# A change to a kernel

A Trainium2 kernel in raw Bass. Each change is traced through the code before it is run; then its result is given, and at the end why.

## The inputs

From the reference program:

~~~python
kernel_name = 'mk_hybrid_d1_jaxref_r8_591ad9'
~~~

The reference program's inputs, by name, type and shape:

~~~text
L0_attn_a_hidden_states: float32 [8, 512, 128]
L0_attn_a_ln_weight: float32 [128]
L0_attn_a_ln_bias: float32 [128]
L0_attn_a_k_weight: float32 [512, 128]
L0_attn_a_q_weight: float32 [512, 128]
L0_attn_a_bias: float32 [128]
L0_attn_b_w_qkv: float32 [384, 128]
L0_attn_b_w_out: float32 [128, 128]
L0_ffn_gate_w: float32 [128, 8]
L0_ffn_gate_b: float32 [8]
L0_ffn_w1: float32 [8, 128, 512]
L0_ffn_b1: float32 [8, 512]
L0_ffn_w2: float32 [8, 512, 128]
L0_ffn_b2: float32 [8, 128]
L0_ffn_ws1: float32 [128, 512]
L0_ffn_bs1: float32 [512]
L0_ffn_ws2: float32 [512, 128]
L0_ffn_bs2: float32 [128]
~~~

## The kernel

This version passes the check below. Parts that the changes do not touch are left out, as marked.

~~~python
from contextlib import ExitStack
import numpy as np
import concourse.bass as bass
from concourse import mybir
ALU = mybir.AluOpType
ACT = mybir.ActivationFunctionType
F32 = mybir.dt.float32
F16 = mybir.dt.float16
BF16 = mybir.dt.bfloat16
U32 = mybir.dt.uint32
I32 = mybir.dt.int32
AX = mybir.AxisListType
RMAX = bass.bass_isa.ReduceOp.max
P = 128
LN_EPS = 1e-5
HEADS, HEAD_DIM = 16, 8
E = 8
# ... lines 18 to 28 left out
RS_TILES = 2
RU = RS_TILES * P
RING = 6
TERMS = ((0, 0), (0, 1), (0, 2), (1, 0), (1, 1), (2, 0))
def wait(engine, semaphore, value):
    if isinstance(value, int) and value <= 0:
# ... lines 35 to 104 left out
def build(nc, x_in, ln_w, ln_b, k_w, q_w, a_bias, w_qkv, w_out, gate_w, gate_b,
          w1, b1, w2, b2, ws1, bs1, ws2, bs2, out):
    B, S, D = x_in.shape
    NG = B * S // GT
    NT = NG * TPG
    TOK = NT * P
    assert D == P and S == GT
    REGION = TOK + RU
    UNITS = (2 * TOK + E * (RU - 1)) // RU
    TABLE = -(-UNITS // 4) * 4
    SPARE = UNITS - 2 * TOK // RU
    HT = NT // 2
    PADS = E + SPARE
# ... lines 118 to 131 left out
    assert FULL_UNITS >= RING
    WE = (E + 1) * HB * P
    KB = len(TERMS) * (E + 1)
    routed = nc.dram_tensor("routed_rows", [E * REGION + SPARE * RU, ROW // 2], I32).ap()
    results = nc.dram_tensor("expert_results", [2 * TOK + PADS * RU, D], F32).ap()
    ctx = ExitStack()
    with ctx:
# ... lines 139 to 172 left out
        onesb, before = sb("onesb", [P, P], BF16), sb("before", [P, P], BF16)
# ... lines 174 to 203 left out
        pad_zeros = sb("pad_zeros", [P, P], I32)
        pad_tails = sb("pad_tails", [P, PADS, RS_TILES, 2], I32)
# ... lines 206 to 210 left out
        assert carved[0] <= YS_AT + (E + 8) * RS_TILES * ROW // 2
        LOW = carve([2, RS_TILES, D])
        carved[0] = YS_AT + (E + 8) * RS_TILES * ROW // 2
# ... lines 214 to 251 left out
        XT2 = carve([RING * RU]).bitcast(F16).rearrange("p (u c t) -> p u c t", u=RING, c=2)
        YT = RR[:].rearrange("p k n -> p (k n)")[:, 0:RING * RU].rearrange("p (u r d) -> p u r d", u=RING, r=RS_TILES)
        HH3 = HHF.rearrange("p r n -> p (r n)")[:, 0:3 * HB * RU].rearrange("p (u n) -> p u n", u=3)
        HL3 = HLF.rearrange("p r n -> p (r n)")[:, 0:3 * HB * RU].rearrange("p (u n) -> p u n", u=3)
        DG = sb("DG", [P, RING, RS_TILES, 2], U32)
# ... lines 257 to 280 left out
        def down_out(k):
            return PC[k % 2][:].rearrange("p (r c d) -> p r c d", r=RS_TILES, c=2)
# ... lines 283 to 290 left out
        for layer in range(2):
# ... lines 292 to 319 left out
        def turns(layer, k):
            return layer * (-(-(UNITS - k) // RING))
# ... lines 322 to 329 left out
            return used(ring, part, slot) + n + 1
        names = """x_first x_second kw_loaded small_loaded w1_loaded w2_loaded consts_made
            scales_made peak_made amax_made amax_reduced gate_split bias_scaled w_hi w_split
            k_squares k_prepared k_rs k_normed setup_t wot_copied pool_passed sp_passed act_passed dve_passed
            bn_done stat_step var_ready root_ready xn_done
            yt_a ysq_a norm_a qt_a bias_added
            s_ready u_ready r_ready
            at_ready sq_ready p3_ready s6_ready p9_ready o_ready ss_ready rx_ready
            xh_ready xl_ready xt_ready gate_ready route_step pm_ready counts_ready places_ready
            gap_ready th_ready routed_out_ready rows_ready
            cb_parts cbt_ready b2_loaded b2_steps scattered0 scattered1 scattered2 scattered3
            h1_ready hh_ready hl_ready y_ready y_copied y_turned
            table_step table_ready pads_made pads_stored
            xt_turned0 xt_turned1 xt_turned2 xt_turned3 xt_turned4 xt_turned5
            tail_loaded0 tail_loaded1 tail_loaded2 tail_loaded3 tail_loaded4 tail_loaded5
            rh_ready gelu_done rhh_ready rhl_ready ro_ready low_made out_done
            result_stored0 result_stored1 result_stored2 result_stored3 result_stored4 result_stored5
            yg_loaded0 yg_loaded1 x_moe1 x_moe
            l_xt l_q_ready l_kv_ready l_qe l_ke l_qf l_kf l_vf
            l_state l_kvm l_out l_nrm l_rnr l_ot l_fin ones_made stored
            aggr_done eps_added root_made shift_made l_xn g_xn""".split()
        s = {n: sem(n) for n in names}
        CHOOSE_STEPS, ROUTE_STEPS = 11, 17
        GATE_STEPS = 5
        CONSTS, SCALE_STEPS, TABLE_STEPS, SMALL = 39, 10, 10, 10
        def roots(norm):
            return norm + 2
        xt_turned = [s[f"xt_turned{i}"] for i in range(RING)]
        tail_loaded = [s[f"tail_loaded{i}"] for i in range(RING)]
        yg_loaded = [s[f"yg_loaded{i}"] for i in range(2)]
        scattered = [s[f"scattered{i}"] for i in range(4)]
        result_stored = [s[f"result_stored{i}"] for i in range(RING)]
        def angles_done(engine, n, h, k):
            engine.wait_ge(a_read[k % 2], read("A", "score", k % 2, 2 * h + k // 2))
        def z_slot(n):
            at = (n + NA - CHUNKS + 1) % NA
            return big[:, at * 1024:(at + 1) * 1024]
        def weight_part(c):
            return slice(c % (CHUNKS // 2) * 2 * WE // CHUNKS, (c % (CHUNKS // 2) + 1) * 2 * WE // CHUNKS)
        x_view = x_in.rearrange("b (p t) d -> p b t d", p=P)
        out_view = out.rearrange("b (p t) d -> p b t d", p=P)
        results_view = results[0:2 * TOK, :].rearrange("(g p n) d -> p g (n d)", p=P, n=2 * TPG)
        def table_values(engine_type, table, stride):
            def values(u, n):
                _, found = nc.values_load_multi_w_load_instructions(
                    table[0:1, bass.ds(u, n)], [engine_type], min_val=0, max_val=(E - 1) * stride,
                    skip_runtime_bounds_check_because="the table's experts are clamped")
                return found
            return values
        block = ctx.enter_context(nc.Block())
        @block.sync
        def _(sp):
            grouped = X[:].rearrange("p (g t) d -> p g t d", t=TPG)
            for half, name in enumerate(("x_first", "x_second")):
                mine = slice(half * NG // 2, (half + 1) * NG // 2)
                sp.dma_start(grouped[:, mine, :, :], x_view[:, mine, :, :]).then_inc(s[name], 16)
            sp.dma_start(KW[:], k_w.rearrange("(b p) d -> p b d", p=P)).then_inc(s["kw_loaded"], 16)
            small = [(LNW[:], ln_w.unsqueeze(1)), (LNB[:], ln_b.unsqueeze(1)),
                     (ABIAS[:], a_bias.partition_broadcast(P)), (GB[:], gate_b.partition_broadcast(P)),
                     (GWT[:], gate_w), (QW[:], q_w.rearrange("(b p) d -> p b d", p=P)),
                     (WQKV[:], w_qkv.rearrange("(b p) d -> p b d", p=P)), (WO[:], w_out),
                     (B1R[0:E * HB, :], b1.rearrange("e (h p) -> (e h) p", p=P)),
                     (B1R[E * HB:(E + 1) * HB, :], bs1.rearrange("(h p) -> h p", p=P)),
                     ]
            for dst, src in small:
                sp.dma_start(dst, src).then_inc(s["small_loaded"], 16)
            assert len(small) == SMALL
            sp.dma_start(w1_stage[:, 0:E * HB * P].rearrange("p (e n) -> p e n", e=E),
                         w1.rearrange("e d n -> d e n")).then_inc(s["w1_loaded"], 16)
            sp.dma_start(w1_stage[:, E * HB * P:WE], ws1).then_inc(s["w1_loaded"], 16)
            sp.dma_start(w2_stage[:, 0:E * HB * P].rearrange("p (e h d) -> p e h d", e=E, h=HB),
                         w2.rearrange("e (h p) d -> p e h d", p=P)).then_inc(s["w2_loaded"], 16)
            sp.dma_start(w2_stage[:, E * HB * P:WE].rearrange("p (h d) -> p h d", h=HB),
                         ws2.rearrange("(h p) d -> p h d", p=P)).then_inc(s["w2_loaded"], 16)
            for i in range(len(TERMS)):
                at = i * (E + 1)
                sp.dma_start(B2A[at:at + E, :], b2).then_inc(s["b2_loaded"], 16)
                sp.dma_start(B2A[at + E:at + E + 1, :],
                             bs2.rearrange("(a d) -> a d", a=1)).then_inc(s["b2_loaded"], 16)
            row_at = [sp.alloc_register(f"row_at{k}") for k in range(RING)]
            for layer in range(2):
                def store_pad(row, n):
                    tiles = routed[bass.ds(row, RU), :].rearrange("(r p) n -> p r n", p=P)
                    zeros = pad_zeros[:].unsqueeze(1).to_broadcast([P, RS_TILES, P])
                    sp.dma_start(tiles[:, :, 0:P], zeros).then_inc(s["pads_stored"], 16)
                    sp.dma_start(tiles[:, :, P:ROW // 2], pad_tails[:, n, :, :]).then_inc(s["pads_stored"], 16)
                if layer == 0:
                    sp.wait_ge(s["pads_made"], 3)
                    for t in range(SPARE):
                        store_pad(E * REGION + t * RU, E + t)
                sp.wait_ge(s["table_ready"], layer + 1)
                for k in range(4):
                    sp.wait_ge(scattered[k], 16 * 2 * TPG * (NG // 4 * layer + 1))
                def pads():
                    for e in range(E):
                        store_pad(sp.value_load(PADI[0:1, e:e + 1], min_val=0, max_val=E * REGION - RU), e)
                def all_rows_stored():
                    sp.wait_ge(s["pads_stored"], 32 * (E * (layer + 1) + SPARE))
                    for k in range(4):
                        sp.wait_ge(scattered[k], 16 * 2 * TPG * (NG // 4) * (layer + 1))
                def first_row(k):
                    return sp.snap(row_at[k], min_val=0, max_val=E * REGION + (SPARE - 1) * RU)
                def load_rows(u, h, k):
                    wait(sp, s["rh_ready"], layer * UNITS + u - RING + 1)
                    settle(sp, s["sp_passed"])
                    sp.reg_load(row_at[k], URI[0:1, bass.ds(u, 1)])
                    unit = routed[bass.ds(first_row(k), RU), :].bitcast(F16)
                    sp.dma_start_transpose(XT2[:, k, :, :], unit[:, 0:2 * P]).then_inc(xt_turned[k], 16)
                    if isinstance(u, int) and u == RING - 1:
                        pads()
                    if isinstance(u, int) and u == FULL_UNITS - 1:
                        all_rows_stored()
                def load_tail(u, h, k):
                    wait(sp, result_stored[k], 16 * RS_TILES * (turns(layer, k) + h))
                    sp.dma_start(DG[:, k, :, :].bitcast(I32),
                                 routed[bass.ds(first_row(k), RU), P:ROW // 2].rearrange(
                                     "(r p) n -> p r n", p=P)).then_inc(tail_loaded[k], 16)
                def load_results(g, passed=False):
                    for k in range(RING):
                        units = -(-(done_units(g) - k) // RING)
                        if not passed:
                            sp.wait_ge(result_stored[k], 16 * RS_TILES * (turns(layer, k) + units))
                    wait(sp, s["x_moe"], layer * NG + g - 1 if g > 1 else 0)
                    sp.dma_start(YG[:, g % 2, :], results_view[:, g, :]).then_inc(yg_loaded[g % 2], 16)
                def store(g):
                    sp.wait_ge(s["x_moe"], NG + 1 + g)
                    sp.dma_start(out_view[:, g, :, :], grouped[:, g, :, :]).then_inc(s["stored"], 16)
                early = {ADDED[g] + 2: g for g in range(NG) if ADDED[g] + 2 < UNITS}
                def early_results(u, h, k):
                    if not isinstance(u, int):
                        return
                    if u in early:
                        assert u - RING >= done_units(early[u]) - 1
                        load_results(early[u], passed=True)
                    for g in range(NG):
                        if layer and u == ADDED[g] + 6:
                            store(g)
                steps(sp, UNITS, RING, [(0, load_rows), (5, load_tail), (5, early_results)], until=LOOPED)
                for g in range(len(early), NG):
                    load_results(g)
            for g in range(NG):
                if ADDED[g] + 6 >= UNITS:
                    store(g)
            sp.wait_ge(s["stored"], 16 * NG)
        @block.gpsimd
        def _(pool):
            made = [0]
            def const(ins):
                made[0] += 1
                ins.then_inc(s["consts_made"], 1)
                pool.wait_ge(s["consts_made"], made[0])
            const(pool.memset(halfneg[:], -0.5))
            const(pool.memset(halfpi[:], HALF_PI))
            const(pool.memset(tiny[:], 1e-30))
            const(pool.memset(ident[:], 0.0))
            const(pool.affine_select(out=ident[:], in_=ident[:], compare_op=ALU.not_equal, fill=1.0,
                                     base=0, pattern=[[-1, P]], channel_multiplier=1))
            const(pool.tensor_copy(identh[:], ident[:]))
            const(pool.memset(onesf[:], 1.0))
            const(pool.memset(onesb[:], 1.0))
            const(pool.affine_select(out=before[:], in_=onesb[:], compare_op=ALU.is_gt, fill=0.0,
                                     base=0, pattern=[[1, P]], channel_multiplier=-1))
            heads = mask[:, 0:D].rearrange("p (h e) -> p h e", h=HEADS)
            const(pool.memset(mask[:], 1.0))
            for view, inner in ((heads, [[0, HEAD_DIM]]), (mask[:, D:D + HEADS], [])):
                const(pool.affine_select(out=view, in_=view, compare_op=ALU.is_ge, fill=0.0, base=0,
                                         pattern=[[-HEAD_DIM, HEADS]] + inner, channel_multiplier=1))
                const(pool.affine_select(out=view, in_=view, compare_op=ALU.is_ge, fill=0.0,
                                         base=HEAD_DIM - 1, pattern=[[HEAD_DIM, HEADS]] + inner,
                                         channel_multiplier=-1))
            const(pool.iota(iota_i[:, 0:E], pattern=[[1, E]], base=0, channel_multiplier=0))
            const(pool.tensor_copy(iota_e[:, 0, :], iota_i[:, 0:E]))
            const(pool.tensor_scalar(region_of[:], iota_e[:, 0, :], float(REGION), None, ALU.mult))
            const(pool.tensor_scalar(down_e[:, 0, :], iota_e[:, 0, :], -1.0, float(E), ALU.mult, ALU.add))
            const(pool.memset(jump_base[:], float(REGION)))
            const(pool.memset(jump_base[:, E - 1:SEGS - E:E], float(REGION - E * REGION)))
            const(pool.memset(STEP_TO[:], 1.0))
            const(pool.memset(STEP_TO[:, 0, E - 1:SEGS - E:E], float(1 - E)))
            const(pool.memset(LEVF[:], 0.0))
            const(pool.memset(TURN[:], 0.0))
            const(pool.iota(iota_i[:, 0:2], pattern=[[32, 2]], base=0, channel_multiplier=1))
            const(pool.tensor_copy(unit_at[:], iota_i[:, 0:2]))
            const(pool.memset(chain_on[:], 1.0))
            const(pool.memset(chain_on[:, :, 0:1], 0.0))
            const(pool.iota(iota_i[:], pattern=[[1, TABLE]], base=0, channel_multiplier=0))
            const(pool.tensor_copy(unit_no[:], iota_i[:]))
            const(pool.iota(dest[:], pattern=[[2 * GT, NG], [2, TPG], [1, 2]], base=0,
                            channel_multiplier=2 * TPG))
            const(pool.memset(CB[:], 1.0))
            const(pool.tensor_copy(identb[:], ident[:]))
            const(pool.memset(term_of[:], 1.0))
            const(pool.affine_select(out=term_of[:], in_=term_of[:], compare_op=ALU.is_ge, fill=0.0, base=0,
# ... lines 522 to 528 left out
            def power(dst, src, n):
                return pool.tensor_tensor(out=dst, in0=src, in1=halfneg[:].to_broadcast([P, n]), op=ALU.pow)
# ... lines 531 to 534 left out
            pool.memset(pad_zeros[:], 0).then_inc(s["pads_made"], 1)
            pool.memset(pad_tails[:], 0).then_inc(s["pads_made"], 1)
            pool.wait_ge(s["pads_made"], 2)
            pool.iota(pad_tails[:, :, :, 0:1], pattern=[[RU, PADS], [P, RS_TILES], [0, 1]], base=2 * TOK,
# ... lines 539 to 541 left out
            def add_bias(g, h, k):
                pool.wait_ge(s["xn_done"], g + 1)
                pool.tensor_tensor(out=X[:, bass.ds(g * TPG, TPG), :], in0=X[:, bass.ds(g * TPG, TPG), :],
                                   in1=ABIAS[:].unsqueeze(1).to_broadcast([P, TPG, D]),
# ... lines 546 to 562 left out
            for layer in range(2):
                def scatter(g, h, slot, tiles=range(TPG)):
                    pool.wait_ge(s["rows_ready"], layer * NG + g + 1)
                    settle(pool, s["pool_passed"])
                    for t in tiles:
# ... lines 568 to 571 left out
                def summed(n):
                    return "y_ready", layer * NG + n
# ... lines 574 to 605 left out
                def store_results(u, h, k):
# ... lines 607 to 609 left out
                    for r in range(RS_TILES):
# ... lines 611 to 613 left out
                def early_root(u, h, k):
                    if isinstance(u, int) and not layer:
# ... lines 616 to 618 left out
                if layer == 0:
                    pool.wait_ge(s["y_ready"], NG)
                    pool.memset(VF[:, :, :, D:D + 1], 1.0).then_inc(s["ones_made"], 1)
                steps(pool, UNITS, RING, [(0, store_results), (0, early_root)], until=LOOPED)
        @block.scalar
        def _(act):
# ... lines 625 to 700 left out
            for layer in range(2):
                def shared_gelu(n, h, k, early=False):
                    if isinstance(n, int) and n < EARLY and not early:
# ... lines 704 to 764 left out
                def gap(half):
                    act.wait_ge(s["gap_ready"], 2 * layer + half + 1)
                    tiles = slice(half * HT, (half + 1) * HT)
                    act.activation(TH[:, tiles], DD[:, tiles], ACT.Tanh, scale=0.5).then_inc(s["th_ready"], 1)
# ... lines 769 to 822 left out
                def later_gap(n, h, k):
                    if isinstance(n, int) and n == 6:
                        gap(1)
                def turn_gates(n, h, k):
# ... lines 827 to 830 left out
                    wait(act, s["y_ready"], layer * NG + g - 1)
                    act.activation(CT[:, slot, :, :].rearrange("p t c -> p (t c)"),
                                   PBk[slot][:].bitcast(BF16)[0:KB, 0:GT], ACT.Copy).then_inc(b_read[slot], 1)
                def copy_sums(n, h, k):
# ... lines 835 to 837 left out
                    act.wait_ge(s["y_ready"], layer * NG + g + 1)
# ... lines 839 to 850 left out
                def routed_low(u, h, k):
# ... lines 852 to 855 left out
                    for r in range(RS_TILES):
# ... lines 857 to 861 left out
                def early_normalise(u, h, k):
                    if isinstance(u, int) and not layer and 0 <= u - (UNITS - 4) < 2:
                        lin_normalise(u - (UNITS - 4))
                steps(act, UNITS, RING, [(4, routed_low, "no table"), (4, early_normalise, "no table"),
# ... lines 866 to 868 left out
        def _(pe):
# ... lines 870 to 918 left out
            for layer in range(2):
# ... lines 920 to 998 left out
                def shared_up(n, h, k, early=False):
                    if isinstance(n, int) and n < EARLY and not early:
# ... lines 1001 to 1070 left out
                def shared_down(n, h, k):
# ... lines 1072 to 1086 left out
                    last.then_inc(s["y_ready"], 1)
# ... lines 1088 to 1114 left out
                def routed_down(u, h, k, w_at):
# ... lines 1116 to 1119 left out
                    for r in range(RS_TILES):
# ... lines 1121 to 1132 left out
                steps(pe, UNITS, RING, [(0, routed_up), (3, routed_down)],
                      table_values(mybir.EngineType.PE, UW, HB * P))
        @block.vector
        def _(dve):
# ... lines 1137 to 1323 left out
            for layer in range(2):
# ... lines 1325 to 1334 left out
                def moments(g, norm):
                    n, tiles = norm_turn[norm, g], slice(g * TPG, (g + 1) * TPG)
# ... lines 1337 to 1342 left out
                    dve.tensor_scalar(VA[:, tiles], MV[:, tiles, 1], LN_EPS, None,
                                      ALU.add).then_inc(s["eps_added"], 1)
                def shift(g, norm):
                    n, tiles = norm_turn[norm, g], slice(g * TPG, (g + 1) * TPG)
                    dve.wait_ge(s["root_made"], n + 1)
                    dve.scalar_tensor_tensor(VB[:, tiles], MV[:, tiles, 0], -1.0, RS[:, tiles], ALU.mult,
# ... lines 1349 to 1379 left out
                def lin_divide(g):
# ... lines 1381 to 1389 left out
                    dve.tensor_tensor(OB2[:, k, :, :].rearrange("p t (n e) -> p t n e", n=HEADS),
                                      o[:, :, 0:D].rearrange("p t (n e) -> p t n e", n=HEADS),
                                      RNR[:, k, :, :].unsqueeze(3).to_broadcast([P, TPG, HEADS, HEAD_DIM]),
# ... lines 1393 to 1422 left out
                def logits(g, h, k, half):
                    n = layer * NG + g
                    dve.wait_ge(s["gate_ready"], n + 1)
                    dve.scalar_tensor_tensor(
                        LG[:, xg(g), :], PC[k][:, 0:TPG * E].rearrange("p (t e) -> p t e", t=TPG), INVG,
                        GB[:].unsqueeze(1).to_broadcast([P, TPG, E]), ALU.mult, ALU.add).then_inc(c_read[k], 1)
                def route_steps(half, before_these):
# ... lines 1430 to 1434 left out
                    def each(a, c):
                        return a[:, half * HT:(half + 1) * HT, c:c + 1].to_broadcast([P, HT, E])
                    return n, step, each
                def choose(half):
# ... lines 1439 to 1443 left out
                    down = down_e[:].to_broadcast([P, HT, E])
# ... lines 1445 to 1460 left out
                def place(half):
# ... lines 1462 to 1472 left out
                    tiles = counts[:, 0:HT * E].rearrange("p (t e) -> p e t", t=HT)
                    step(dve.tensor_copy(D1[:, :, 0], PADF[:] if half else region_of[:]),
                         dve.tensor_copy(D1[:, :, 1:HT], tiles[:, :, 0:HT - 1]))
# ... lines 1476 to 1478 left out
                    dve.tensor_tensor(PADF[:], EX[:, :, HT - 1], tiles[:, :, HT - 1],
# ... lines 1480 to 1484 left out
                    dve.wait_ge(places_read, places_free + 1)
                    if half == 0:
                        dve.tensor_tensor(LEVC[:, 0, :], PADF[:], region_of[:], ALU.subtract)
                        dve.scalar_tensor_tensor(LEVC[:, 1, :], PADF[:], float(RU - 1), region_of[:], ALU.add,
                                                 ALU.subtract)
                    else:
                        dve.scalar_tensor_tensor(LEVC[:, 2:LEVELS - 1, :],
                                                 EX[:, :, TPG:HT:TPG].rearrange("p e t -> p t e"), float(RU - 1),
                                                 region_of[:].unsqueeze(1).to_broadcast([P, LEVELS - 3, E]),
                                                 ALU.add, ALU.subtract)
                        dve.scalar_tensor_tensor(LEVC[:, LEVELS - 1, :], PADF[:], float(RU - 1), region_of[:],
                                                 ALU.add, ALU.subtract)
                    step(*[dve.tensor_tensor(SLT[:, c, :, :], PLACE, OH[:, c, :, :], ALU.mult)
                           for c in range(2)])
                    for c in range(2):
                        ins = dve.tensor_reduce(SLF[:, mine, c], SLT[:, c, :, :], AX.X, ALU.add)
                    ins.then_inc(s["routed_out_ready"], 1)
                    assert n[0] == done * ROUTE_STEPS, n[0]
                    dve.wait_ge(s["routed_out_ready"], done)
                def rows(g):
                    slot = g % 4
                    wait(dve, scattered[slot], 16 * 2 * TPG * (layer * (NG // 4) + g // 4))
                    settle(dve, s["dve_passed"])
                    dve.tensor_copy(XHL[:, slot, :, :, 0:2 * P], XR[:, xg(g), :].unsqueeze(2).to_broadcast(
                        [P, TPG, 2, 2 * P]))
                    dve.tensor_copy(XHL[:, slot, :, :, AT_DEST:AT_GATE].bitcast(I32),
                                    dest[:, xg(g), :].unsqueeze(3))
                    dve.tensor_scalar(XHL[:, slot, :, :, AT_GATE:ROW].bitcast(F32),
                                      GW[:, xg(g), :].unsqueeze(3), INV2, None, ALU.mult)
                    dve.tensor_copy(SLQ[:, slot, :, :], SLF[:, xg(g), :]).then_inc(s["rows_ready"], 1)
                def gate_parts(half):
                    done = [(2 * layer + half) * GATE_STEPS]
                    mine = slice(half * HT, (half + 1) * HT)
                    def step(ins):
                        done[0] += 1
                        ins.then_inc(s["cb_parts"], 1)
                        dve.wait_ge(s["cb_parts"], done[0])
                    def block(first, n):
                        at = first * (E + 1)
                        return CB6[:, mine, at:at + n * (E + 1)].rearrange("p t (c e) -> p t c e", c=n)
                    def times(a, n):
                        return a.unsqueeze(2).to_broadcast([P, HT, n, E + 1])
                    if half == 0:
                        wait(dve, s["cbt_ready"], layer * NG)
                    step(dve.tensor_copy(block(0, 3), times(CB[:, mine, :], 3)))
                    step(dve.tensor_tensor(CBR[:], CB[:, mine, :], CB6[:, mine, 0:E + 1], ALU.subtract))
                    step(dve.tensor_copy(block(3, 2), times(CBR[:], 2)))
                    step(dve.tensor_tensor(CBR[:], CBR[:], CB6[:, mine, 3 * (E + 1):4 * (E + 1)], ALU.subtract))
                    step(dve.tensor_copy(CB6[:, mine, 5 * (E + 1):KB], CBR[:]))
                    assert done[0] == (2 * layer + half + 1) * GATE_STEPS
                def shared_split(n, h, k, early=False):
                    if n < 2 and not early:
                        return
                    m, slot = layer * NA + n, k // 2
                    dve.wait_ge(a_read[k % 2], read("A", sp_, k % 2, 2 * h + k // 2))
                    g = 2 * h + k // 2
                    wait(dve, s["y_ready"], layer * NG + g - 1)
                    b = slice(2 * (k % 2), 2 * (k % 2) + 2)
                    hf = HF[:, k, :].rearrange("p (b t) -> p b t", b=2)
                    dve.tensor_scalar(HH[:, slot, b, :], hf, SH, None, ALU.mult).then_inc(s["hh_ready"], 1)
                    dve.wait_ge(s["hh_ready"], m + 1)
                    dve.scalar_tensor_tensor(HL[:, slot, b, :], hf, SH, HH[:, slot, b, :], ALU.mult,
                                             ALU.subtract).then_inc(s["hl_ready"], 1)
                def shared_add(n, h, k):
                    if k % 2 == 0:
                        return
                    g, slot = 2 * h + k // 2, k // 2
                    dve.wait_ge(s["y_turned"], layer * NG + g + 1)
                    dve.tensor_tensor(X[:, xg(g), :], PC[slot][:].rearrange("p (t d) -> p t d", t=TPG),
                                      X[:, xg(g), :], ALU.add).then_inc(c_read[slot], 1)
                def table():
                    n = [layer * TABLE_STEPS]
                    def step(*several):
                        n[0] += 1
                        several[-1].then_inc(s["table_step"], 1)
                        dve.wait_ge(s["table_step"], n[0])
                    one, few = slice(0, 1), slice(0, 32)
                    counts, shifted_ = LEVC[few], LEVI[few]
                    level = LEVF[few]
                    step(dve.tensor_copy(shifted_, counts))
                    step(dve.tensor_scalar(shifted_, shifted_, RU.bit_length() - 1, None, ALU.logical_shift_right))
                    step(dve.tensor_copy(level[:, E:].rearrange("p (l e) -> p l e", e=E), shifted_))
                    if layer:
                        dve.wait_ge(s["pads_stored"], 32 * (E * layer + SPARE))
                        for k in range(RING):
                            dve.wait_ge(result_stored[k], 16 * RS_TILES * turns(layer, k))
                    dve.tensor_copy(PADI[one], PADF[one])
                    step(dve.tensor_tensor(LEN[few], level[:, E:], level[:, 0:SEGS], ALU.subtract),
                         dve.tensor_tensor(CHOSEN[few, 0, 0, 0:SEGS - 1], level[:, 1:SEGS], level[:, E:SEGS + E - 1],
                                           ALU.subtract),
                         dve.tensor_scalar(CHOSEN[few, 0, 0, SEGS - 1:SEGS], level[:, SEGS + E - 1:], -1.0, None,
                                           ALU.mult))
                    step(dve.tensor_tensor_scan(CUM[few], onesf[few, 0:SEGS], LEN[few], 0.0, ALU.mult, ALU.add),
                         dve.scalar_tensor_tensor(STEP_TO[few, 1, :], CHOSEN[few, 0, 0, :], float(RU), jump_base[few],
                                                  ALU.mult, ALU.add))
                    step(dve.tensor_tensor(BEGUN[few], unit_at[few].unsqueeze(2).to_broadcast([32, 2, SEGS]),
                                           CUM[few].unsqueeze(1).to_broadcast([32, 2, SEGS]), ALU.is_ge))
                    step(dve.tensor_tensor(CHOSEN[few], BEGUN[few].unsqueeze(1).to_broadcast([32, 2, 2, SEGS]),
                                           STEP_TO[few].unsqueeze(2).to_broadcast([32, 2, 2, SEGS]), ALU.mult))
                    step(dve.tensor_reduce(TURN[few, :, 0], CHOSEN[few].rearrange("p a h n -> p (a h) n"), AX.X,
                                           ALU.add))
                    step(dve.transpose(TURNED[few].rearrange("p a n -> p (a n)"),
                                       TURN[few].rearrange("p a n -> p (a n)")))
                    flat = TURNED[one].rearrange("p a n -> p (a n)")
                    expert, row = flat[:, 0:TABLE], flat[:, 64:64 + TABLE]
                    step(dve.tensor_scalar(UW[one], expert, float(E - 1), float(HB * P), ALU.min, ALU.mult),
                         dve.tensor_scalar(UB[one], expert, float(E - 1), float(HB), ALU.min, ALU.mult))
                    assert n[0] == layer * TABLE_STEPS + TABLE_STEPS, n[0]
                    dve.scalar_tensor_tensor(URI[one], unit_no[one], float(RU), row, ALU.mult,
                                             ALU.add).then_inc(s["table_ready"], 1)
                def early_split(n):
                    shared_split(n, 0, n, early=True)
                def between(n, h, k):
                    if n == 3:
                        choose(1)
                    if n == 5:
                        place(1)
                    if n in rows_at:
                        rows(rows_at[n])
                    if n == 6:
                        table()
                    if n == 8:
                        gate_parts(1)
                rows_at = {5: 4, 7: 5, 9: 6, 11: 7}
                if layer:
                    straight(NG, [(0, lin_combine), (1, lin_elu_k), (4, gate_logits), (0, lin_shift), (3, gate_lo),
                                  (1, lin_mask), (1, lin_elu_q), (2, lin_add), (1, lin_divide), (2, gate_shift)],
                             until=NG - 1)
                    lin_combine(NG - 1)
                    lin_elu_k(NG - 2)
                    gate_logits(NG - 5)
                    lin_shift(NG - 1)
                    gate_lo(NG - 4)
                    lin_mask(NG - 2)
                    lin_elu_q(NG - 2)
                    choose(0)
                    place(0)
                    rows(0)
                    lin_add(NG - 3)
                    lin_divide(NG - 2)
                    gate_shift(NG - 3)
                    lin_elu_k(NG - 1)
                    gate_logits(NG - 4)
                    gate_lo(NG - 3)
                    lin_mask(NG - 1)
                    lin_elu_q(NG - 1)
                    rows(1)
                    lin_add(NG - 2)
                    lin_divide(NG - 1)
                    gate_shift(NG - 2)
                    gate_logits(NG - 3)
                    gate_lo(NG - 2)
                    rows(2)
                    lin_add(NG - 1)
                    gate_parts(0)
                    gate_shift(NG - 1)
                    early_split(0)
                    gate_lo(NG - 1)
                    gate_logits(NG - 2)
                    rows(3)
                    early_split(1)
                    gate_logits(NG - 1)
                else:
                    by_units(NG, [(6, first_hi), (0, third, 1), (6, gate_lo), (4, first_shift), (8, gate_logits),
                                  (1, ninth, 1), (3, first_add)], until=NA - 1)
                    third(NA - 1)
                    first_hi(NG - 4)
# ... lines 1652 to 1690 left out
                def routed_out(u, h, k):
# ... lines 1692 to 1695 left out
                    wait(dve, result_stored[k], 16 * RS_TILES * (turns(layer, k) + h))
                    settle(dve, s["dve_passed"])
                    for r in range(RS_TILES):
# ... lines 1699 to 1702 left out
                def early_add(u, h, k):
                    if not isinstance(u, int):
# ... lines 1705 to 1713 left out
                steps(dve, UNITS, RING, [(4, routed_out), (4, early_add), (1, routed_split)],
# ... lines 1715 to 1737 left out
~~~

## The check

Each version is built for the chip and then run in the instruction-level simulator with its race detector on. The run must end, and the outputs must be finite and agree with the reference within bounds. A version can fail by a data race, a semaphore race, a deadlock, NaN or inf, wrong values, a read of memory that it has not written, or a refusal by the build. The simulator fills memory that was never written with NaN and refuses most reads of bytes that still belong to an earlier tile.

## Change 1, to the kernel above

~~~diff
--- before.py
+++ after.py
@@ -410,8 +410,6 @@
             for layer in range(2):
                 def store_pad(row, n):
                     tiles = routed[bass.ds(row, RU), :].rearrange("(r p) n -> p r n", p=P)
-                    zeros = pad_zeros[:].unsqueeze(1).to_broadcast([P, RS_TILES, P])
-                    sp.dma_start(tiles[:, :, 0:P], zeros).then_inc(s["pads_stored"], 16)
                     sp.dma_start(tiles[:, :, P:ROW // 2], pad_tails[:, n, :, :]).then_inc(s["pads_stored"], 16)
                 if layer == 0:
                     sp.wait_ge(s["pads_made"], 3)
@@ -424,7 +422,7 @@
                     for e in range(E):
                         store_pad(sp.value_load(PADI[0:1, e:e + 1], min_val=0, max_val=E * REGION - RU), e)
                 def all_rows_stored():
-                    sp.wait_ge(s["pads_stored"], 32 * (E * (layer + 1) + SPARE))
+                    sp.wait_ge(s["pads_stored"], 16 * (E * (layer + 1) + SPARE))
                     for k in range(4):
                         sp.wait_ge(scattered[k], 16 * 2 * TPG * (NG // 4) * (layer + 1))
                 def first_row(k):
@@ -1565,7 +1563,7 @@
                     step(dve.tensor_scalar(shifted_, shifted_, RU.bit_length() - 1, None, ALU.logical_shift_right))
                     step(dve.tensor_copy(level[:, E:].rearrange("p (l e) -> p l e", e=E), shifted_))
                     if layer:
-                        dve.wait_ge(s["pads_stored"], 32 * (E * layer + SPARE))
+                        dve.wait_ge(s["pads_stored"], 16 * (E * layer + SPARE))
                         for k in range(RING):
                             dve.wait_ge(result_stored[k], 16 * RS_TILES * turns(layer, k))
                     dve.tensor_copy(PADI[one], PADF[one])
~~~

### Trace

1. The diff, in order.
 - `store_pad`: drops the `zeros` view of `pad_zeros` and the DMA to `tiles[:, :, 0:P]` of `routed`. The DMA of `pad_tails[:, n, :, :]` to `tiles[:, :, P:ROW // 2]` remains, so each call now adds 16 to `pads_stored`, not 32.
 - `all_rows_stored`: factor 32 becomes 16.
 - `table()` under `if layer:`: factor 32 becomes 16.

2. Do the new thresholds still mean "all pads landed"? In layer 0, the SPARE calls run first and `pads()` adds E more, giving 16*(SPARE + E) in total. `all_rows_stored` at layer 0 waits for 16*(E*1 + SPARE), which is that full total. In layer 1 only `pads()` runs, so the total is 16*(2E + SPARE), and the wait is 16*(E*2 + SPARE). The vector wait in layer 1 is 16*(E*1 + SPARE), the whole of layer 0. Every threshold equals the sum of all increments issued before it, so partial completions of several DMAs cannot satisfy it early. The Trainium skill's DMA page warns that a shared semaphore can be filled by a later DMA's early completions; here no further pad store is issued before the vector wait. Layer 1's `pads()` comes after `table_ready >= 2`, which `table()` raises after that wait. The counts close, with no hang and no semaphore race.

3. Are names or producers orphaned? `pad_zeros` is still memset on Pool with `pads_made` +1, and `sp.wait_ge(s["pads_made"], 3)` keeps its value. An unread buffer does no harm. The remaining source, `pad_tails`, is covered by that same wait.

4. Who now writes columns 0:P of the pad rows? `routed` is `[E * REGION + SPARE * RU, ROW // 2]` int32, an internal DRAM tensor. The tail is 2 int32 wide, as `pad_tails` ends in 2. Its row writers are the Pool scatters, which carry `XHL` rows for real tokens, and `store_pad`. The scatter lines themselves are left out, but the waits `16 * 2 * TPG * ...` count one DMA per tile and choice, so 2*TOK rows in all, placed at the `SLQ` slots. The removed DMA was the printed writer of columns 0:128 for pad rows. In layer 0 nothing earlier has filled them.

5. Are those bytes read? `load_rows` takes `unit = routed[bass.ds(first_row(k), RU), :].bitcast(F16)` and transposes `unit[:, 0:2 * P]`: 256 rows, 256 fp16, exactly int32 columns 0:128. For an expert with 300 rows, its first unit reads rows 0..255, all real. Its second reads rows 256..511, of which 300..511 are pad. `PADI` is taken from `PADF`, the end of that expert's rows, and `store_pad` covers 256 rows from there with tails only. The 212 rows therefore hold only dest and gate. Only if every expert's count were a multiple of 256 would there be none; then the spare units, whose rows begin at `E * REGION`, would be read with no x at all. With UNITS = (2*TOK + E*255)//256 fixed, either kind of pad is certain to be read in layer 0. The middle and last trips of the ring do the same, in slots k = u % 6.

6. Can the unwritten values stay harmless? Each token is one column of `XT2`, and the later products keep tokens apart, as far as is printed: the pad result carries its own dest at or above `2 * TOK` from the Pool iota base, while `results_view` covers only `results[0:2 * TOK, :]`. So the final `out` would probably be unaffected. However, the check fills unwritten memory with NaN, and NaN on the way counts. The pad's fp16 columns enter `XT2`, then the up matmul, the GELU and the split. The zero gate does not rescue them, since NaN times 0 is NaN; `results` pad rows receive NaN. Nothing printed clears it between the transpose and the PE.

7. Layer 1, briefly: pad rows may hold finite leftovers of layer 0 or still be unwritten; spare rows are still unwritten. Ordering of the remaining tail store against `load_tail` rests on `all_rows_stored` at `u == FULL_UNITS - 1`, with the full count from step 2.

8. Weighing: semaphores balance, and no new hazard appears. The only fault is the missing zero fill, met at a layer 0 transpose of a partly filled or spare unit, on every schedule. The expected symptom is NaN from never-written DRAM spreading through the expert computation. A report naming the unwritten read itself is the near alternative. A pass is conceivable only if NaN confined to discarded rows is tolerated. Forecast: NaN on the way.

Verdict before the run: it produces NaN or inf (chance of passing: 14 in 100).

### Result

The version produced NaN or inf.

~~~text
NonfiniteError: routed_rows has 8448 nan elements, 12.890625%
~~~

## Trying a fix

Steps 4 to 6 found this: `load_rows` transposes pad rows whose columns `0:P` nobody wrote. In the message, 8448 is 33 rows of 256 fp16, out of 65536 in one unit. The repair needs finite x columns in every pad, still with one DMA per `store_pad`.

~~~diff
--- before.py
+++ after.py
@@ -135,4 +135,5 @@
     routed = nc.dram_tensor("routed_rows", [E * REGION + SPARE * RU, ROW // 2], I32).ap()
     results = nc.dram_tensor("expert_results", [2 * TOK + PADS * RU, D], F32).ap()
+    pad_image = nc.dram_tensor("pad_image", [PADS * RU, ROW // 2], I32).ap()
     ctx = ExitStack()
     with ctx:
@@ -411,7 +412,14 @@
                 def store_pad(row, n):
                     tiles = routed[bass.ds(row, RU), :].rearrange("(r p) n -> p r n", p=P)
-                    sp.dma_start(tiles[:, :, P:ROW // 2], pad_tails[:, n, :, :]).then_inc(s["pads_stored"], 16)
+                    image = pad_image[n * RU:(n + 1) * RU, :].rearrange("(r p) n -> p r n", p=P)
+                    sp.dma_start(tiles, image).then_inc(s["pads_stored"], 16)
                 if layer == 0:
                     sp.wait_ge(s["pads_made"], 3)
+                    all_pads = pad_image.rearrange("(t p) n -> p t n", p=P)
+                    zeros = pad_zeros[:].unsqueeze(1).to_broadcast([P, PADS * RS_TILES, P])
+                    sp.dma_start(all_pads[:, :, 0:P], zeros).then_inc(s["pads_stored"], 16)
+                    sp.dma_start(all_pads[:, :, P:ROW // 2],
+                                 pad_tails[:].rearrange("p n r c -> p (n r) c")).then_inc(s["pads_stored"], 16)
+                    sp.wait_ge(s["pads_stored"], 32)
                     for t in range(SPARE):
                         store_pad(E * REGION + t * RU, E + t)
@@ -423,5 +431,5 @@
                         store_pad(sp.value_load(PADI[0:1, e:e + 1], min_val=0, max_val=E * REGION - RU), e)
                 def all_rows_stored():
-                    sp.wait_ge(s["pads_stored"], 16 * (E * (layer + 1) + SPARE))
+                    sp.wait_ge(s["pads_stored"], 16 * (E * (layer + 1) + SPARE + 2))
                     for k in range(4):
                         sp.wait_ge(scattered[k], 16 * 2 * TPG * (NG // 4) * (layer + 1))
@@ -1564,5 +1572,5 @@
                     step(dve.tensor_copy(level[:, E:].rearrange("p (l e) -> p l e", e=E), shifted_))
                     if layer:
-                        dve.wait_ge(s["pads_stored"], 16 * (E * layer + SPARE))
+                        dve.wait_ge(s["pads_stored"], 16 * (E * layer + SPARE + 2))
                         for k in range(RING):
                             dve.wait_ge(result_stored[k], 16 * RS_TILES * turns(layer, k))
~~~

Two DMAs build complete pad rows once in DRAM, and the wait for 32 lets them land before any copy reads them. Each `store_pad` then writes whole rows with one DMA, in both layers, over the bytes that the passing version wrote. The two extra increments are in both later thresholds. The new risks are the added DRAM tensor and a DRAM-to-DRAM copy with a register-held destination. A pass is likely. Chance of passing: 87 in 100.

The patched version passed the check.

The run confirms that whole pad rows copied from `pad_image` remove the NaN and that both thresholds hold with the added 2; the patched version was not run on a chip. It cures the fault. One DMA per `store_pad` stays, but each again moves the x columns, and SP now waits for 32 before the spare stores. Another place to mend, not tried: zero those columns of `routed` once, with the Pool scatters waiting for it.

## Why change 1 failed

The deciding rule is the check: memory never written is NaN, and a NaN that a DMA reads as a float, here as fp16, fails the version, whether or not its result is used later. Before the change, `sp.dma_start(tiles[:, :, 0:P], zeros)` wrote finite x columns in every pad row, and `all_rows_stored` waited for that store together with the tails.

On a chip the pad rows would hold whatever DRAM held. `results_view` reads only rows below `2 * TOK`, and pad tails name destinations starting at `2 * TOK`, so harm looks unlikely. The expert matmuls and the result store are left out, so it is unsettled; not run.

The trace in hindsight. The forecast was right, and steps 4 and 5 decided it. Step 5's 300-row expert is an invented example. Step 5 is too broad in "The middle and last trips of the ring do the same": every trip transposes whole units, but a unit full of real rows, as in its own "rows 0..255, all real", reads no pad.

Step 6 follows NaN through "the up matmul, the GELU and the split", which rests on left-out lines; the report names `routed_rows`, so the stop was likely at the read. Of step 8's two symptoms, the near alternative, a report naming the unwritten read, is closer. The result settles step 8's doubt whether NaN in discarded rows is tolerated: it is not. Step 2's counts recompute correctly, and the patched version adds the two increments of its image stores to them.

To carry over. When a change drops a zero fill of padding, find every reader that takes the full padded block, and check whether another writer covers those exact rows and columns, even if the padded results are discarded later.
